# A change to a kernel

A Trainium2 kernel in Tile for eight cores. Each change is traced through the code before it is run; then its result is given, and at the end why.

## The reference

~~~python
import numpy as np
import jax
import jax.numpy as jnp
def _softmax(x, axis=-1):
    return jax.nn.softmax(x, axis=axis)
def _gelu(x):
    return jax.nn.gelu(x, approximate=True)
def _silu(x):
    return jax.nn.silu(x)
def _sigmoid(x):
    return jax.nn.sigmoid(x)
def _layernorm(x, axis=-1, eps=1e-5):
    m = jnp.mean(x, axis=axis, keepdims=True)
    v = jnp.var(x, axis=axis, keepdims=True)
    return (x - m) / jnp.sqrt(v + eps)
def _scatter_add(tgt, idx, src, axis=0):
    return tgt.at[idx].add(src)
def _segment_sum(src, seg, n):
    return jax.ops.segment_sum(src, seg, n)
kernel_name = 'mk_conv_preact_d1_conv_nhwc256_26b083'
def setup_float32(seed: int = 0):
    np.random.seed(seed)
    _w = jnp.asarray
    def _rec_inputs():
        import jax
        import jax.numpy as jnp
        _gk = jax.random.key(0)
        x = -0.0003957 + 1 * jax.random.normal(jax.random.fold_in(_gk, 1), (16, 56, 56, 256), jnp.float32)
        return x
    x = _rec_inputs()
    def _L0_conv_setup():
        import jax, jax.numpy as jnp
        import numpy as np
        def _threshold(w):
            return 0.7 * jnp.mean(jnp.abs(w))
        def _compute_alpha(w):
            t = _threshold(w)
            kept = jnp.where(w > t, w, 0.0) + jnp.where(w < -t, w, 0.0)
            kept_abs = jnp.abs(kept)
            n = jnp.sum((kept_abs > 0).astype(w.dtype))
            return jnp.sum(kept_abs) / n
        def _ternary(w):
            t = _threshold(w)
            return jnp.sign(jnp.sign(w + t) + jnp.sign(w - t))
        key = jax.random.key(0)
        k1, k2 = jax.random.split(key)
        x = jax.random.normal(k1, (16, 56, 56, 256), dtype=jnp.float32)
        W = jax.random.normal(k2, (3, 3, 256, 256), dtype=jnp.float32) * 0.02
        b = jnp.zeros((256,), dtype=jnp.float32)
        return {'x': x, 'W': W, 'b': b}
    _L0_conv_all = _L0_conv_setup()
    _L0_conv_in = {k: v for k, v in _L0_conv_all.items() if k in ('W', 'b', )}
    del _L0_conv_all
    return {
        "x": x,
        "L0_conv_W": _L0_conv_in["W"],
        "L0_conv_b": _L0_conv_in["b"],
    }
def reference_float32(x, L0_conv_W, L0_conv_b):
    import jax
    import jax.numpy as jnp
    def _L0_conv_ref(x, W, b):
        import jax, jax.numpy as jnp
        import numpy as np
        def _threshold(w):
            return 0.7 * jnp.mean(jnp.abs(w))
        def _compute_alpha(w):
            t = _threshold(w)
            kept = jnp.where(w > t, w, 0.0) + jnp.where(w < -t, w, 0.0)
            kept_abs = jnp.abs(kept)
            n = jnp.sum((kept_abs > 0).astype(w.dtype))
            return jnp.sum(kept_abs) / n
        def _ternary(w):
            t = _threshold(w)
            return jnp.sign(jnp.sign(w + t) + jnp.sign(w - t))
        alpha = _compute_alpha(W)
        w_q = alpha * _ternary(W)
        y = jax.lax.conv_general_dilated(x, w_q, window_strides=(1, 1), padding='SAME', dimension_numbers=('NHWC', 'HWIO', 'NHWC'))
        return jax.nn.relu(y + b)
    def _gn(v, G=32, eps=1e-5):
        B_, H_, W_, C_ = v.shape
        g = v.reshape(B_, H_, W_, G, C_ // G)
        m = jnp.mean(g, axis=(1, 2, 4), keepdims=True)
        s = jnp.var(g, axis=(1, 2, 4), keepdims=True)
        return ((g - m) / jnp.sqrt(s + eps)).reshape(v.shape)
    def _ln_c(v, eps=1e-6):
        m = jnp.mean(v, axis=-1, keepdims=True)
        s = jnp.var(v, axis=-1, keepdims=True)
        return (v - m) / jnp.sqrt(s + eps)
    def _ln_t(v, eps=1e-5):
        m = jnp.mean(v, axis=-1, keepdims=True)
        s = jnp.var(v, axis=-1, keepdims=True)
        return (v - m) / jnp.sqrt(s + eps)
    def _to_tokens(v):
        B_, H_, W_, C_ = v.shape
        return v.reshape(B_, H_ * W_, C_)
    def _from_tokens(t, like):
        return t.reshape(like.shape)
    x = x + _L0_conv_ref(_gn(x), L0_conv_W, L0_conv_b)
    return x
_drawn_inputs = setup_float32
def setup_float32(seed=0):
    import zlib
    import numpy as np
    out = dict(_drawn_inputs(seed))
    spreads = {'L0_conv_b': (0.0, 0.1)}
    factors = {}
    for name, (base, spread) in spreads.items():
        noise = np.random.default_rng([zlib.crc32(name.encode()), seed]).standard_normal(out[name].shape)
        drawn = base * np.exp(spread * noise) if base else spread * noise
        out[name] = jnp.asarray(drawn.astype(out[name].dtype))
    for name, factor in factors.items():
        out[name] = (out[name] * factor).astype(out[name].dtype)
    return out
def setup_inputs():
    return {k: jnp.asarray(v).astype(jnp.bfloat16) for k, v in setup_float32(0).items()}
def reference(**inputs):
    out = reference_float32(**{k: v.astype(jnp.float32) for k, v in inputs.items()})
    return jax.tree.map(lambda v: v.astype(jnp.bfloat16), out)
~~~

## The kernel

This version passes the check below.

~~~python
from concourse import bass, mybir
from concourse.libnrt import PhysicalAddress, get_dma_mask_from_physical, logical_to_physical_core_id
BF = mybir.dt.bfloat16
F32 = mybir.dt.float32
ALU = mybir.AluOpType
ACTF = mybir.ActivationFunctionType
AX = mybir.AxisListType
D = 6
LA = 2
NR = 24
HD = (NR - 1) % D
IMG = 1568
CR = 2
WARM = 5
SPLIT = (21, 22)
def input_shard_spec():
    return {"x": (("core_a", "core_b", "hbm"), None, None, None)}
def _phys(base, k, arm):
    return logical_to_physical_core_id(base + k, arm.node_id_4, trn_type="TRN2")
def kernel(tc, ins, outs):
    nc = tc.nc
    x, w, b, out = ins["x"], ins["L0_conv_W"], ins["L0_conv_b"], outs[0]
    pid = nc.sync.partition_id()
    pin = tc.keep_in_program_order
    xf = x.rearrange("b h (w t) c -> (b h w) (t c)", t=2)
    of = out.rearrange("b h (w t) c -> (b h w) (t c)", t=2).rearrange("(s i q) f -> s i q f", s=8, i=2)
    wf = w.rearrange("a b (k p) c -> k p (a b) c", p=128)
    with (
        tc.sbuf_pool(name="big", bufs=1) as big,
        tc.sbuf_pool(name="tmp", bufs=2) as tmp,
        tc.psum_pool(name="pa", bufs=2) as pa,
        tc.psum_pool(name="pb", bufs=2) as pb,
        tc.psum_pool(name="pt", bufs=3) as pt,
        tc.psum_pool(name="pm", bufs=1) as pm,
    ):
        xn = big.tile([128, 2, 12, 516], BF, name="xn")
        xl = big.tile([128, 516], BF, name="xl")
        h = big.tile([128, 2, 4, IMG], BF, name="h")
        V = big.tile([128, 2, 2, 4, 58 * 28], BF, name="V")
        VL = big.tile([128, 8, 3, 64], BF, name="VL")
        wr = big.tile([128, 2, 9, 256], BF, name="wr")
        T = big.tile([128, 2, 3, 3, 256], BF, name="T")
        U12 = big.tile([128, 2, 3, 2, 256], BF, name="U12")
        bb = big.tile([128, 256], BF, name="bb")
        B = big.tile([128, 256], F32, name="B")
        ident = big.tile([128, 128], BF, name="ident")
        identf = big.tile([128, 128], F32, name="identf")
        onesb = big.tile([128, 1], BF, name="onesb")
        onesf = big.tile([128, 128], F32, name="onesf")
        gm = big.tile([128, 128], F32, name="gm")
        recv = [big.tile([128, 7, 512], BF, name=f"recv{d}") for d in range(D)]
        recvl = big.tile([64, 7, 512], BF, name="recvl")
        xh = big.tile([128, 2, 128], BF, name="xh")
        first = big.tile([128, 64], BF, name="first")
        def load(i, t0, n):
            q0 = i * IMG + t0 * 128
            nc.sync.dma_start(out=xn[:, i, t0:t0 + n, 2:514], in_=xf[q0:q0 + n * 128, :].rearrange("(t p) f -> p t f", p=128))
        def load_left(i):
            nc.sync.dma_start(out=xl[32 * i:32 * i + 32, 2:514], in_=xf[i * IMG + 1536:(i + 1) * IMG, :])
        warm = big.tile([128, 512], BF, name="warm")
        nc.vector.memset(warm[:], 0.0)
        nc.vector.memset(xl[:], 0.0)
        load(0, 0, 2)
        for k in range(2):
            nc.sync.dma_start(out=wr[:, k], in_=wf[k])
        load(0, 2, 2)
        load(0, 4, 2)
        load_left(0)
        load(0, 6, 2)
        load(0, 8, 2)
        load(0, 10, 1)
        load(0, 11, 1)
        nc.sync.dma_start(out=bb[:], in_=b[None, :].to_broadcast([128, 256]))
        for par in range(2):
            nc.sync.dma_start_transpose(out=h[:, 1, par::2, :], in_=xf[IMG:2 * IMG, par * 256:par * 256 + 256])
        load(1, 0, 6)
        load(1, 6, 5)
        halves = xn[:, 1, 11, 2:514].rearrange("p (h t c) -> p h t c", h=2, t=2)
        H0 = 11 * 128
        for u in range(2):
            rows = xf[IMG + H0 + 64 * u:IMG + H0 + 64 * u + 64, :].rearrange("p (t s c) -> s p t c", t=2, s=2)
            for s in range(2):
                nc.sync.dma_start(out=halves[64 * s:64 * s + 64, u], in_=rows[s])
        for i in range(2):
            rows = xf[i * IMG + 1536:(i + 1) * IMG, :].rearrange("p (t s c) -> s p t c", t=2, s=2)
            for s in range(2):
                nc.sync.dma_start(out=xh[64 * s + 32 * i:64 * s + 32 * i + 32], in_=rows[s])
        epst = big.tile([128, 1], F32, name="epst")
        nc.vector.memset(epst[:], 1e-5)
        nc.vector.memset(onesf[:], 1.0)
        nc.vector.memset(onesb[:], 1.0)
        tiny = big.tile([128, 1], F32, name="tiny")
        nc.scalar.activation(tiny[:], epst[:], ACTF.Sqrt)
        wu = pa.tile([128, 2, 256], F32, name="A")
        def keep_warm(n):
            for _ in range(n):
                pin(nc.tensor.matmul(wu[:].rearrange("p a c -> p (a c)"), lhsT=warm[:, 0:128], rhs=warm[:], start=True, stop=True))
        keep_warm(WARM)
        wps = pb.tile([128, 4], F32, name="Bp")
        misc = pm.tile([128, 512], F32, name="misc")
        gram, aps = misc[:, 0:258], misc[:, 260:265]
        cnt = pa.tile([128, 2, 256], F32, name="A")
        nps = cnt[:, 0, 0:1]
        def fill(n):
            for _ in range(n):
                pin(nc.tensor.matmul(cnt[:, 1], lhsT=warm[:, 0:128], rhs=warm[:, 0:256], start=False, stop=True, skip_group_check=True))
        mps = [misc[:, 272 + 4 * i:276 + 4 * i] for i in range(2)]
        nc.gpsimd.memset(ident[:], 1.0)
        nc.gpsimd.affine_select(out=ident[:], in_=ident[:], compare_op=ALU.is_equal, fill=0.0, base=0, pattern=[[-1, 128]], channel_multiplier=1)
        nc.gpsimd.memset(identf[:], 1.0)
        nc.gpsimd.affine_select(out=identf[:], in_=identf[:], compare_op=ALU.is_equal, fill=0.0, base=0, pattern=[[-1, 128]], channel_multiplier=1)
        nc.gpsimd.memset(gm[:], -1.0 / (8 * 3136))
        nc.gpsimd.affine_select(out=gm[:], in_=gm[:], compare_op=ALU.is_ge, fill=0.0, base=0, pattern=[[-8, 16], [0, 8]], channel_multiplier=1)
        nc.gpsimd.affine_select(out=gm[:], in_=gm[:], compare_op=ALU.is_ge, fill=0.0, base=7, pattern=[[8, 16], [0, 8]], channel_multiplier=-1)
        nc.gpsimd.memset(xl[:, 0:2], 1.0)
        nc.gpsimd.memset(xl[:, 514:516], 1.0)
        nc.gpsimd.memset(xn[:, 0, :, 0:2], 1.0)
        nc.gpsimd.memset(xn[:, 0, :, 514:516], 1.0)
        Vp = V[:].rearrange("p i k j f -> p (i k j) f")
        nc.gpsimd.memset(Vp[:, 0:8, 0:28], 0.0)
        nc.gpsimd.memset(Vp[:, 0:8, 57 * 28:58 * 28], 0.0)
        ws = big.tile([128, 4], F32, name="ws")
        aw = V[:, 1].rearrange("p k j f -> p (k j f)")[:, 0:4608].rearrange("p (k f) -> p k f", k=2)
        a4 = aw.rearrange("p k (d e c) -> p (k d) e c", e=3, c=256)
        junk = big.tile([128, 1568], BF, name="junk")
        wk = [wr[:, k].rearrange("p a c -> p (a c)") for k in range(2)]
        cut = (1792, 1344)
        nth = big.tile([128, 1], F32, name="nth")
        acc = big.tile([128, 5], F32, name="acc")
        def sgn(k, eng, r):
            pin(eng.tensor_scalar(T[:, k].rearrange("p d e c -> p (d e) c")[:, r], wr[:, k, r], 0.0, 0.5, op0=ALU.is_ge, op1=ALU.subtract))
        tp1 = pt.tile([128, 4, 256], BF, name="tp")
        def weights():
            i16 = mybir.dt.int16
            for k in range(2):
                c = cut[k]
                pin(nc.scalar.activation(aw[:, k, 0:c], wk[k][:, 0:c], ACTF.Abs, accum_out=ws[:, k:k + 1]))
                if k == 0:
                    sgn(0, nc.vector, slice(0, 9))
                pin(nc.vector.tensor_reduce(ws[:, 2 + k:3 + k], wk[k][:, c:2304], axis=AX.X, op=ALU.add, apply_absolute_value=True))
                pin(nc.vector.tensor_scalar(aw[:, k, c:2304].bitcast(i16), wk[k][:, c:2304].bitcast(i16), 0x7FFF, None, op0=ALU.bitwise_and))
            keep_warm(11)
            grams(2)
            pin(nc.tensor.matmul(wps[:], lhsT=onesf[:], rhs=ws[:], start=True, stop=True))
            sgn(1, nc.vector, slice(0, 6))
            grams(3)
            transposes(0, 2, 1, True, tp1)
            pin(nc.vector.tensor_reduce(tot[:], wps[:], axis=AX.X, op=ALU.add))
            pin(nc.vector.tensor_scalar(th[:], tot[:], 0.7 / 589824.0, None, op0=ALU.mult))
            pin(nc.vector.tensor_scalar(nth[:], tot[:], -0.7 / 589824.0, None, op0=ALU.mult))
        th = big.tile([128, 1], F32, name="th")
        tot = big.tile([128, 1], F32, name="tot")
        T4 = T[:].rearrange("p k d e c -> p (k d) e c")
        U4 = U12[:].rearrange("p k d e c -> p (k d) e c")
        a5 = aw.rearrange("p k (d e c) -> p (k d) e c", e=3, c=256)
        scratch = V[:, 1].rearrange("p k j f -> p (k j f)")
        g02 = scratch[:, 4608:7680].rearrange("p (a e c) -> p a e c", e=2, c=256)
        g1 = scratch[:, 7680:9216].rearrange("p (a c) -> p a c", c=256)
        s02 = scratch[:, 9216:10752].rearrange("p (a c) -> p a c", c=256)
        even = slice(0, 3, 2)
        def mask02():
            pin(nc.vector.tensor_scalar(g1, a5[:, :, 1], th[:, 0:1], None, op0=ALU.is_ge))
            pin(nc.vector.tensor_scalar(g02, a5[:, :, even], th[:, 0:1], None, op0=ALU.is_ge))
        def ternary(e, c=slice(0, 6)):
            pin(nc.vector.tensor_tensor(T4[:, c, e], g02[:, c, e // 2], T4[:, c, e], ALU.mult))
        def ternary1(c):
            pin(nc.gpsimd.tensor_tensor(T4[:, c, 1], g1[:, c], T4[:, c, 1], ALU.mult))
        def ssum(c, eng):
            pin(eng.tensor_tensor(s02[:, c], T4[:, c, 0], T4[:, c, 2], ALU.add))
        def count(e):
            mk = (g02[:, :, e // 2] if e != 1 else g1).rearrange("p a (b c) -> p a b c", c=128)
            for n in range(12):
                pin(nc.tensor.matmul(nps, lhsT=mk[:, n // 2, n % 2], rhs=onesb[:], start=(e == 0 and n == 0), stop=(e == 1 and n == 11), skip_group_check=True))
        def kept_sum(n, c0, c1):
            a = aw.rearrange("p k f -> p (k f)")
            dst = U12[:].rearrange("p k d e c -> p (k d e c)") if n == 0 else junk
            pin(nc.scalar.activation(dst[:, 0:c1 - c0], a[:, c0:c1], ACTF.Relu, bias=nth[:, 0:1], accum_out=acc[:, 1 + n:2 + n]))
        def usum(j, c):
            pin(nc.vector.tensor_tensor(U4[:, c, j], s02[:, c], T4[:, c, 1], (ALU.add, ALU.subtract)[j]))
        def rhs_of(j, k, dy):
            if j == 0:
                return T[:, k, dy, 0]
            if j == 3:
                return T[:, k, dy, 2]
            return U12[:, k, dy, j - 1]
        sums = big.tile([128, 2, 2], F32, name="sums")
        sqs = big.tile([128, 2, 4], F32, name="sqs")
        SC = [big.tile([128, 4], F32, name=f"SC{i}") for i in range(2)]
        def nat(i, t):
            if t < 12:
                return xn[:, i, t, 2:514], slice(0, 128), ident[:], 128
            return xl[:, 2:514], slice(0, 128), ident[:, 0:32], 32
        def grams(t):
            src, K, _, _ = nat(0, t)
            for par in range(2):
                for k in range(2):
                    s = src[:, par * 256 + k * 128:par * 256 + k * 128 + 128]
                    first, last = (t == 0 and par == 0), (t == 11 and par == 1)
                    one, g = 257 * k, 1 + 128 * k
                    if par == k:
                        wide = xn[:, 0, t] if t < 12 else xl
                        pin(nc.tensor.matmul(gram[:, 129 * k:129 * k + 129], lhsT=s, rhs=wide[:, 1 + 385 * k:130 + 385 * k], start=first and k == 0, stop=last, skip_group_check=True))
                        continue
                    pin(nc.tensor.matmul(gram[:, g:g + 128], lhsT=s, rhs=s, start=False, stop=last, skip_group_check=True))
                    pin(nc.tensor.matmul(gram[:, one:one + 1], lhsT=s, rhs=onesb[K, :], start=False, stop=last, skip_group_check=True))
        def transposes(i, t0, n, pinned=False, tp=None, at=0):
            if tp is None:
                tp = pt.tile([128, 4, 256], BF, name="tp")
            for tt in range(n):
                src, K, idm, wd = nat(i, t0 + tt)
                for par in range(2):
                    for k in range(2):
                        s = src[:, par * 256 + k * 128:par * 256 + k * 128 + 128]
                        tr = nc.tensor.transpose(tp[:, 2 * k + par, at + tt * 128:at + tt * 128 + wd], s, idm)
                        if pinned:
                            pin(tr)
            return tp, slice(t0 * 128, t0 * 128 + n * wd), n * wd
        def evac_raw(i, got):
            tp, f, wd = got
            pin(nc.scalar.copy(h[:, i, :, f], tp[:, :, 0:wd]))
        def evac_norm(i, got):
            tp, f, wd = got
            for k in range(2):
                pin(nc.scalar.activation(h[:, i, 2 * k:2 * k + 2, f], tp[:, 2 * k:2 * k + 2, 0:wd], ACTF.Identity, scale=SC[i][:, k:k + 1], bias=SC[i][:, 2 + k:3 + k]))
        own_pairs = big.tile([128, 2, 784], F32, name="pairs")
        def pairs(k, g):
            if k:
                return own_pairs[:, g]
            return wr[:, g].rearrange("p a c -> p (a c)").bitcast(F32)[:, 0:784]
        def pool_sum(k, g):
            f = slice(784 * g, 784 * g + 784)
            pin(nc.gpsimd.tensor_tensor(pairs(k, g), h[:, 1, 2 * k, f], h[:, 1, 2 * k + 1, f], ALU.add))
        def pair_moment(k, g):
            pin(nc.scalar.activation(junk[:, 0:784], pairs(k, g), ACTF.Copy, accum_out=sums[:, k, g:g + 1]))
        def square_moment(n):
            k, g = divmod(n, 4)
            src = h[:, 1, 2 * k + g // 2, 784 * (g % 2):784 * (g % 2) + 784]
            pin(nc.scalar.activation(junk[:, 0:784], src, ACTF.Square, accum_out=sqs[:, k, g:g + 1]))
        def stats(i, part=None):
            P = pin
            sc = SC[i]
            if part in (None, 0):
                st = st_t[i]
                if i == 0:
                    P(nc.vector.tensor_copy(st[:, 0:2], gram[:, 0:258:257]))
                    for k in range(2):
                        jk = tmp.tile([128, 128], F32, name="jk")
                        P(nc.vector.scalar_tensor_tensor(out=jk[:], in0=gram[:, 1 + k * 128:129 + k * 128], scalar=1.0, in1=identf[:], op0=ALU.mult, op1=ALU.mult, accum_out=st[:, 2 + k:3 + k]))
                else:
                    P(nc.vector.tensor_reduce(st[:, 0:2], sums[:], axis=AX.X, op=ALU.add))
                    P(nc.vector.tensor_reduce(st[:, 2:4], sqs[:], axis=AX.X, op=ALU.add))
            if part == (5 if i == 0 else 4):
                st = st_t[i]
                P(nc.tensor.matmul(mps[i], lhsT=gm[:], rhs=st[:], start=False, stop=True, skip_group_check=True))
            if part in (None, 1):
                mv = mv_t[i]
                for k in range(2):
                    m = mps[i]
                    P(nc.vector.tensor_scalar(sc[:, k:k + 1], m[:, k:k + 1], m[:, k:k + 1], m[:, 2 + k:3 + k], op0=ALU.mult, op1=ALU.add))
                P(nc.vector.tensor_copy(mv[:], mps[i]))
                P(nc.scalar.activation(sc[:, 0:2], sc[:, 0:2], ACTF.Sqrt, scale=-1.0, bias=epst[:]))
            if part in (None, 2):
                mv = mv_t[i]
                P(nc.vector.reciprocal(sc[:, 0:2], sc[:, 0:2]))
                if i == 1:
                    P(nc.vector.tensor_scalar(sc[:, 0:2], sc[:, 0:2], al[:, 0:1], None, op0=ALU.mult))
                if i == 0:
                    alpha(0)
                    scale_head((0,))
                P(nc.vector.tensor_tensor(sc[:, 2:4], mv[:, 0:2], sc[:, 0:2], ALU.mult))
        st_t = [big.tile([128, 4], F32, name=f"st{i}") for i in range(2)]
        mv_t = [big.tile([128, 4], F32, name=f"mv{i}") for i in range(2)]
        head = big.tile([128, 2, 168], F32, name="head")
        bias2x = big.tile([128, 2], F32, name="bias2x")
        def raw_head():
            P = lambda ins: pin(ins)
            r, ro = slice(0, 6), slice(1, 7)
            e, o = h5[:, 0, 0, :, r], h5[:, 0, 1, :, r]
            ef, off = h4[:, 0, 0, :, 0:168], h4[:, 0, 1, :, 0:168]
            P(nc.gpsimd.tensor_tensor(V5[:, 0, 0, :, ro][:, :, :, 1:28], o[:, :, :, 0:27], o[:, :, :, 1:28], ALU.subtract))
            P(nc.gpsimd.tensor_tensor(V5[:, 0, 3, :, ro][:, :, :, 0:27], e[:, :, :, 0:27], e[:, :, :, 1:28], ALU.subtract))
            P(nc.gpsimd.tensor_tensor(V[:, 0, :, 2, 28:196], off, ef, ALU.subtract))
            P(nc.gpsimd.tensor_tensor(head[:], ef, off, ALU.add))
        def edge_head(j):
            for k in range(2):
                e, o = h5[:, 0, 0, k, 0:6], h5[:, 0, 1, k, 0:6]
                if j == 0:
                    pin(nc.vector.tensor_scalar(V5[:, 0, 0, k, 1:7, 0:1], o[:, :, 0:1], mv_t[0][:, k:k + 1], -1.0, op0=ALU.add, op1=ALU.mult))
                else:
                    pin(nc.scalar.activation(V5[:, 0, 3, k, 1:7, 27:28], e[:, :, 27:28], ACTF.Identity, bias=mv_t[0][:, k:k + 1]))
        def scale_head(js):
            for k in range(2):
                sc = SC[0][:, k:k + 1]
                if js == (1,):
                    pin(nc.gpsimd.tensor_scalar(V[:, 0, k, 1, 28:196], head[:, k], sc, bias2x[:, k:k + 1], op0=ALU.mult, op1=ALU.add))
                else:
                    v = V[:, 0, k, js[0]:js[-1] + 1, 28:196]
                    pin(nc.vector.tensor_scalar(v, v, sc, None, op0=ALU.mult))
        def norm(i, f0, f1, P=lambda ins: ins, ks=(0, 1)):
            for k in ks:
                hk = h[:, i, 2 * k:2 * k + 2, f0:f1]
                pin(nc.scalar.activation(hk, hk, ACTF.Identity, scale=SC[i][:, k:k + 1], bias=SC[i][:, 2 + k:3 + k]))
        h5 = h[:].rearrange("p i (k e) (r c) -> p i e k r c", e=2, c=28)
        h4 = h[:].rearrange("p i (k e) f -> p i e k f", e=2)
        V5 = V[:].rearrange("p i k j (r c) -> p i j k r c", c=28)
        def borders(i, r0, r1):
            r, ro = slice(r0, r1), slice(r0 + 1, r1 + 1)
            e, o = h5[:, i, 0, :, r], h5[:, i, 1, :, r]
            pin(nc.gpsimd.tensor_scalar(V5[:, i, 0, :, ro][:, :, :, 0:1], o[:, :, :, 0:1], -1.0, None, op0=ALU.mult))
            pin(nc.gpsimd.tensor_copy(V5[:, i, 3, :, ro][:, :, :, 27:28], e[:, :, :, 27:28]))
        def wino_pool(i, r0, r1, P=lambda ins: ins):
            f, fo = slice(r0 * 28, r1 * 28), slice(r0 * 28 + 28, r1 * 28 + 28)
            ef, off = h4[:, i, 0, :, f], h4[:, i, 1, :, f]
            P(nc.gpsimd.tensor_tensor(V[:, i, :, 1, fo], ef, off, ALU.add))
            P(nc.gpsimd.tensor_tensor(V[:, i, :, 2, fo], off, ef, ALU.subtract))
        late = []
        def drain():
            for op in late:
                op()
            late.clear()
        def wino(i, r0, r1, js=(0, 3, 1, 2), P=lambda ins: ins, edges=True):
            r, ro = slice(r0, r1), slice(r0 + 1, r1 + 1)
            f, fo = slice(r0 * 28, r1 * 28), slice(r0 * 28 + 28, r1 * 28 + 28)
            e, o = h5[:, i, 0, :, r], h5[:, i, 1, :, r]
            ef, off = h4[:, i, 0, :, f], h4[:, i, 1, :, f]
            v = [V5[:, i, j, :, ro] for j in range(4)]
            for j in js:
                if j == 0:
                    P(nc.vector.tensor_tensor(v[0][:, :, :, 1:28], o[:, :, :, 0:27], o[:, :, :, 1:28], ALU.subtract))
                    if edges:
                        late.append(lambda: P(nc.vector.tensor_scalar(v[0][:, :, :, 0:1], o[:, :, :, 0:1], -1.0, None, op0=ALU.mult)))
                elif j == 3:
                    P(nc.vector.tensor_tensor(v[3][:, :, :, 0:27], e[:, :, :, 0:27], e[:, :, :, 1:28], ALU.subtract))
                    if edges:
                        late.append(lambda: P(nc.vector.tensor_copy(v[3][:, :, :, 27:28], e[:, :, :, 27:28])))
                elif j == 1:
                    P(nc.vector.tensor_tensor(V[:, i, :, 1, fo], ef, off, ALU.add))
                else:
                    P(nc.vector.tensor_tensor(V[:, i, :, 2, fo], off, ef, ALU.subtract))
        def left(i):
            Vi = V[:, i].rearrange("p k j f -> p (k j) f")
            for dy in range(3):
                dst, src = VL[:, :, dy, 32 * i:32 * i + 32], Vi[:, :, 1536 + dy * 28:1568 + dy * 28]
                if i == 0:
                    pin(nc.scalar.activation(dst, src, ACTF.Identity, scale=al[:, 0:1]))
                else:
                    pin(nc.scalar.copy(dst, src))
        al = big.tile([128, 2], F32, name="al")
        nk = big.tile([128, 2], F32, name="nk")
        rc = big.tile([128, 2], F32, name="rc")
        def alpha(step):
            if step == 0:
                pin(nc.vector.tensor_copy(acc[:, 0:1], nps))
                pin(nc.vector.tensor_scalar(acc[:, 4:5], nps, th[:, 0:1], None, op0=ALU.mult))
            elif step == 1:
                pin(nc.tensor.matmul(aps, lhsT=onesf[:], rhs=acc[:], start=False, stop=True, skip_group_check=True))
            elif step == 2:
                pin(nc.vector.tensor_copy(nk[:, 0:1], aps[:, 0:1]))
                pin(nc.vector.tensor_reduce(nk[:, 1:2], aps[:, 1:5], axis=AX.X, op=ALU.add))
            else:
                pin(nc.vector.reciprocal(rc[:], nk[:]))
                pin(nc.vector.tensor_scalar(B[:], bb[:], nk[:, 0:1], rc[:, 1:2], op0=ALU.mult, op1=ALU.mult))
                pin(nc.gpsimd.tensor_scalar(al[:, 0:1], nk[:, 1:2], rc[:, 0:1], 2.0, op0=ALU.mult, op1=ALU.mult))
        ps = {}
        p3 = {}
        def mm(i, t, js, P=lambda ins: ins):
            M = 128 if t < 12 else 64
            if (i, t) not in ps:
                ps[i, t] = (pa.tile([128, 2, 256], F32, name="A"), pt.tile([128, 2, 256], F32, name="tp") if (i, t) == (0, 1) else pb.tile([128, 2, 256], F32, name="Bp"))
            A, Bp = ps[i, t]
            if (i, t) not in p3:
                p3[i, t] = pt.tile([128, 2, 256], F32, name="tp") if (i, t) > (0, 1) else Bp
            last = p3[i, t]
            for j in js:
                dst = (Bp[:M, 0], A[:M, 0], A[:M, 1], last[:M, 1])[j]
                for n in range(6):
                    k, dy = divmod(n, 3)
                    lhsT = V[:, i, k, j, t * 128 + dy * 28:t * 128 + dy * 28 + 128]
                    P(nc.tensor.matmul(dst, lhsT=lhsT, rhs=rhs_of(j, k, dy), start=(n == 0), stop=(n == 5)))
        def evac(i, t, P=lambda ins: ins):
            M = 128 if t < 12 else 64
            A, Bp = ps[i, t]
            m1 = tmp.tile([128, 256], F32, name="m1")
            p = tmp.tile([128, 256], F32, name="p")
            q = tmp.tile([128, 256], F32, name="q")
            y = tmp.tile([128, 512], F32, name="y")
            r = tmp.tile([128, 512], BF, name="r")
            P(nc.vector.tensor_tensor(m1[:M], A[:M, 0], B[:M], ALU.add))
            drain()
            P(nc.vector.tensor_tensor(p[:M], m1[:M], A[:M, 1], ALU.add))
            P(nc.vector.tensor_tensor(q[:M], m1[:M], A[:M, 1], ALU.subtract))
            for e, u, op in ((0, p, ALU.add), (1, q, ALU.subtract)):
                c = slice(256 * e, 256 * e + 256)
                P(nc.vector.scalar_tensor_tensor(out=y[:, c], in0=u[:], scalar=0.5, in1=(Bp, p3[i, t])[e][:, e], op0=ALU.mult, op1=op))
                P(nc.scalar.activation(r[:, c], y[:, c], ACTF.Relu, scale=al[:, 0:1]))
            xr = xn[:, i, t, 2:514] if t < 12 else xl[:, 2:514]
            return lambda: P(nc.vector.tensor_tensor(xr, r[:M], xr, ALU.add))
        def mm_half(u):
            A = pa.tile([128, 2, 256], F32, name="A")
            Bp = pb.tile([128, 2, 256], F32, name="Bp")
            C = pt.tile([128, 2, 256], F32, name="tp")
            banks = (Bp[:, 0], A[:, 0], A[:, 1], C[:, 1])
            for j in (1, 2, 0, 3):
                if j == 1:
                    for s in range(2):
                        pin(nc.tensor.matmul(banks[1][64 * s:64 * s + 64, 0:128], lhsT=first[:], rhs=bb[:, 128 * s:128 * s + 128], start=True, stop=False))
                for n in range(6):
                    dy, k = divmod(n, 2)
                    f = H0 + 64 * u + dy * 28
                    lhsT = V[:, 1, k, j, f:f + 64] if u < 2 else VL[:, 4 * k + j, dy]
                    for s in range(2):
                        o = banks[j][64 * s:64 * s + 64, 0:128]
                        pin(nc.tensor.matmul(o, lhsT=lhsT, rhs=rhs_of(j, k, dy)[:, 128 * s:128 * s + 128], start=(n == 0 and j != 1), stop=(n == 5)))
            return banks
        def evac_scaled(banks, bias, w):
            m1 = tmp.tile([128, 256], F32, name="m1")
            p = tmp.tile([128, 256], F32, name="p")
            q = tmp.tile([128, 256], F32, name="q")
            y = tmp.tile([128, 2, 256], F32, name="y")
            if bias is None:
                pin(nc.scalar.copy(m1[:, 0:w], banks[1][:, 0:w]))
            else:
                pin(nc.vector.tensor_tensor(m1[:, 0:w], banks[1][:, 0:w], bias[:], ALU.add))
            drain()
            pin(nc.vector.tensor_tensor(p[:, 0:w], m1[:, 0:w], banks[2][:, 0:w], ALU.add))
            pin(nc.vector.tensor_tensor(q[:, 0:w], m1[:, 0:w], banks[2][:, 0:w], ALU.subtract))
            for e, u, op in ((0, p, ALU.add), (1, q, ALU.subtract)):
                pin(nc.vector.scalar_tensor_tensor(out=y[:, e, 0:w], in0=u[:, 0:w], scalar=0.5, in1=banks[3 * e][:, 0:w], op0=ALU.mult, op1=op))
                yield e, y[:, e, 0:w]
        def evac_full(t):
            A, Bp = ps[1, t]
            r = tmp.tile([128, 2, 256], BF, name="r")
            xr = xn[:, 1, t, 2:514].rearrange("p (e c) -> p e c", e=2)
            (e0, y0), (e1, y1) = evac_scaled((Bp[:, 0], A[:, 0], A[:, 1], p3[1, t][:, 1]), bb, 256)
            pin(nc.scalar.activation(r[:, 0], y0, ACTF.Relu))
            pin(nc.vector.scalar_tensor_tensor(out=xr[:, 1], in0=y1, scalar=0.0, in1=xr[:, 1], op0=ALU.max, op1=ALU.add))
            pin(nc.vector.tensor_tensor(xr[:, 0], r[:, 0], xr[:, 0], ALU.add))
        def evac_split(cc, t):
            A, Bp = ps[1, t]
            xr = xn[:, 1, t, 2:514].rearrange("p (e c) -> p e c", e=2)
            for e, y in evac_scaled((Bp[:, 0], A[:, 0], A[:, 1], p3[1, t][:, 1]), bb, 256):
                pin(nc.vector.scalar_tensor_tensor(out=xr[:, e], in0=y, scalar=0.0, in1=xr[:, e], op0=ALU.max, op1=ALU.add))
                send_part(cc, 12 + t, e)
        def evac_half(u, banks):
            r = tmp.tile([128, 2, 256], BF, name="r")
            xr, xo = half_x(u), half_out(u).rearrange("p (t s c) -> p s t c", t=2, s=2)
            for e, y in evac_scaled(banks, None, 128):
                if u < 2:
                    pin(nc.scalar.activation(r[:, e, 0:128], y, ACTF.Relu))
                else:
                    for s in range(2):
                        z = slice(64 * s, 64 * s + 64)
                        pin(nc.vector.scalar_tensor_tensor(out=xo[:, s, e], in0=y[z], scalar=0.0, in1=xr[z, e], op0=ALU.max, op1=ALU.add))
            if u < 2:
                for s in range(2):
                    z = slice(64 * s, 64 * s + 64)
                    pin(nc.vector.tensor_tensor(xo[:, s], r[z, :, 0:128], xr[z], ALU.add))
        def half_out(u):
            if u < 2:
                return wr[64 * u:64 * u + 64, 0, 0:2].rearrange("p a c -> p (a c)")
            return wr[0:64, 0, 2:4].rearrange("p a c -> p (a c)")
        def half_x(u):
            return halves[:, u] if u < 2 else xh[:]
        def half_recv(u):
            return recv[HD][64 * u:64 * u + 64] if u < 2 else recvl[:]
        def send_half(cc, u):
            credits = cc.sems[D + 2:]
            sem = (cc.sems[HD], cc.sems[D + 1], cc.sems[D])[u]
            xo, into = half_out(u), half_recv(u)
            for arm in tc.SwitchCoreId([mybir.EngineType.Pool]):
                rank = arm.logical % 8
                base = arm.logical - rank
                me = arm.pa.phys
                ph0 = _phys(base, 0, arm)
                if rank == 0:
                    total = sum(bin(get_dma_mask_from_physical(_phys(base, k, arm), me)).count("1") for k in range(1, 8))
                    cc.wait_inc(sem, total, acquire=[into])
                else:
                    p0 = PhysicalAddress.from_phys(ph0, node_id=arm.node_id_4)
                    m = get_dma_mask_from_physical(me, ph0)
                    if u == 0:
                        cc.wait_inc(credits[HD], CR, block_collective=True)
                    cc.remote_dma(into[:, rank - 1], xo, remote_sem=sem, pid=p0.pnc, routing_id=p0.rid, dma_engine_mask=m)
            pieces = [(1, H0 + 64 * u, 64, 0)] if u < 2 else [(j, 1536, 32, 32 * j) for j in range(2)]
            for j, q0, n, o in pieces:
                nc.sync.dma_start(out=of[0, j, q0:q0 + n, :], in_=xo[o:o + n], cond=(pid == 0))
            for j, q0, n, o in pieces:
                nc.sync.dma_start(out=of[1:8, j, q0:q0 + n, :].rearrange("s p f -> p s f"), in_=into[o:o + n], cond=(pid == 0))
        def send_part(cc, rr, e):
            credits = cc.sems[D + 2:]
            d = rr % D
            t = rr - 12
            sem = cc.sems[d] if e == 0 else cc.sems[2 * D + 2 + SPLIT.index(rr)]
            c = slice(256 * e, 256 * e + 256)
            mine, into = xn[:, 1, t, 2 + 256 * e:258 + 256 * e], recv[d][:, :, c]
            for arm in tc.SwitchCoreId([mybir.EngineType.Pool]):
                rank = arm.logical % 8
                base = arm.logical - rank
                me = arm.pa.phys
                ph0 = _phys(base, 0, arm)
                if rank == 0:
                    total = sum(bin(get_dma_mask_from_physical(_phys(base, k, arm), me)).count("1") for k in range(1, 8))
                    g = (rr + LA) % D
                    if e == 0 and rr + LA < NR:
                        cc.remote_sem_update_broadcast(credits[g], release=[recv[g][:]])
                        cc.wait_inc(credits[g], CR, acquire=[recv[g][:]])
                    cc.wait_inc(sem, total, acquire=[into])
                else:
                    p0 = PhysicalAddress.from_phys(ph0, node_id=arm.node_id_4)
                    m = get_dma_mask_from_physical(me, ph0)
                    if e == 0:
                        cc.wait_inc(credits[d], CR, block_collective=True)
                    cc.remote_dma(recv[d][:, rank - 1, c], mine, remote_sem=sem, pid=p0.pnc, routing_id=p0.rid, dma_engine_mask=m)
            q = slice(t * 128, t * 128 + 128)
            nc.sync.dma_start(out=of[0, 1, q, c], in_=mine, cond=(pid == 0))
            nc.sync.dma_start(out=of[1:8, 1, q, c].rearrange("s p f -> p s f"), in_=into, cond=(pid == 0))
        def send(cc, rr):
            recv_sems, credits = cc.sems[:D], cc.sems[D + 2:]
            d = rr % D
            i, t = divmod(rr, 12)
            for arm in tc.SwitchCoreId([mybir.EngineType.Pool]):
                rank = arm.logical % 8
                base = arm.logical - rank
                me = arm.pa.phys
                ph0 = _phys(base, 0, arm)
                if rank == 0:
                    total = sum(bin(get_dma_mask_from_physical(_phys(base, k, arm), me)).count("1") for k in range(1, 8))
                    if rr == 0:
                        cc.wait_entry_barrier(synchronizes=[recv[0][:]])
                    g = (rr + LA) % D
                    if D <= rr + LA < NR:
                        cc.remote_sem_update_broadcast(credits[g], release=[recv[g][:]])
                        cc.wait_inc(credits[g], CR, acquire=[recv[g][:]])
                    cc.wait_inc(recv_sems[d], total, acquire=[recv[d][:]])
                else:
                    p0 = PhysicalAddress.from_phys(ph0, node_id=arm.node_id_4)
                    m = get_dma_mask_from_physical(me, ph0)
                    if rr >= D:
                        cc.wait_inc(credits[d], CR, block_collective=True)
                    cc.remote_dma(recv[d][:, rank - 1], xn[:, i, t, 2:514], remote_sem=recv_sems[d], pid=p0.pnc, routing_id=p0.rid, dma_engine_mask=m)
            q = slice(t * 128, t * 128 + 128)
            nc.sync.dma_start(out=of[0, i, q, :], in_=xn[:, i, t, 2:514], cond=(pid == 0))
            nc.sync.dma_start(out=of[1:8, i, q, :].rearrange("s p f -> p s f"), in_=recv[d][:], cond=(pid == 0))
        g0 = transposes(0, 0, 2, True)
        for t in range(2):
            grams(t)
        tp0 = g0[0]
        pin(nc.scalar.copy(h[:, 0, :, 0:168], tp0[:, :, 0:168]))
        raw_head()
        weights()
        for t in (4, 5, 12, 6, 7, 8, 9, 10, 11):
            grams(t)
        kept_sum(0, 0, 3072)
        kept_sum(1, 3072, 3968)
        mask02()
        sgn(1, nc.vector, slice(6, 9))
        ternary1(slice(0, 3))
        ternary1(slice(3, 6))
        ternary(0)
        ternary(2, slice(0, 1))
        transposes(0, 3, 1, True, tp1, 128)
        q1 = (tp1, slice(256, 512), 256)
        stats(0, 0)
        count(0)
        count(2)
        stats(0, 5)
        ternary(2, slice(1, 5))
        ssum(slice(0, 3), nc.gpsimd)
        count(1)
        stats(0, 1)
        ssum(slice(3, 4), nc.gpsimd)
        edge_head(0)
        edge_head(3)
        q2 = transposes(0, 4, 2, True, pb.tile([128, 4, 256], BF, name="Bp"))
        q3 = transposes(0, 6, 2, True)
        stats(0, 2)
        pin(nc.vector.tensor_scalar(bias2x[:], SC[0][:, 2:4], 2.0, None, op0=ALU.mult))
        scale_head((2, 3))
        ternary(2, slice(5, 6))
        ssum(slice(4, 6), nc.vector)
        usum(0, slice(0, 3))
        scale_head((1,))
        for k in range(2):
            pin(nc.scalar.activation(h[:, 0, 2 * k:2 * k + 2, 168:256], tp0[:, 2 * k:2 * k + 2, 168:256], ACTF.Identity, scale=SC[0][:, k:k + 1], bias=SC[0][:, 2 + k:3 + k]))
        evac_norm(0, q1)
        kept_sum(2, 3968, 4608)
        borders(0, 6, 11)
        pin(nc.gpsimd.memset(recvl[:, 0, 0:2], 0.0))
        usum(0, slice(3, 6))
        usum(1, slice(0, 3))
        usum(1, slice(3, 6))
        q4 = pa.tile([128, 4, 256], BF, name="A")
        transposes(0, 8, 1, True, q4)
        mm(0, 0, (0, 3), pin)
        transposes(0, 9, 1, True, q4, 128)
        q4 = (q4, slice(1024, 1280), 256)
        mm(0, 0, (1,), pin)
        evac_norm(0, q4)
        evac_norm(0, q2)
        wino(0, 6, 11, (0, 3), pin, False)
        rows1 = [(7 * c, 7 * c + 7) for c in range(8)]
        with tc.collective(replica_groups=[list(range(8))], shared_outs=[*[r[:] for r in recv], recvl[:]], sems=2 * D + 2 + len(SPLIT)) as cc:
            mm(0, 0, (2,), pin)
            alpha(1)
            alpha(2)
            wino_pool(0, 6, 11, pin)
            alpha(3)
            wino_pool(0, 11, 15, pin)
            wino_pool(0, 15, 20, pin)
            mm(0, 1, (0, 3, 1, 2), pin)
            nc.gpsimd.memset(Vp[:, 8:16, 0:28], 0.0)
            nc.gpsimd.memset(Vp[:, 8:16, 57 * 28:58 * 28], 0.0)
            def bias2():
                nc.gpsimd.tensor_scalar(bb[:], bb[:], 2.0, None, op0=ALU.mult)
                nc.gpsimd.memset(first[:], 0.0)
                nc.gpsimd.memset(first[0:1], 1.0)
            def fold(c, js=(0, 3)):
                return (1, *rows1[c], js)
            dve = {0: (0, 11, 15, (0, 3)), 1: (0, 15, 20, (0, 3)), 2: (0, 20, 25, (0, 3)), 3: (0, 25, 29, (0, 3)),
                   4: (0, 29, 38, (0, 3)), 5: (0, 38, 47, (0, 3)), 6: (0, 47, 56, (0, 3)),
                   9: fold(0), 10: fold(1), 11: fold(2), 12: fold(3), 13: fold(4), 15: fold(5), 17: fold(6), 19: fold(7)}
            pool = {0: (0, 20, 25), 1: (0, 25, 29), 2: (0, 29, 38), 4: (0, 38, 47), 6: (0, 47, 56)}
            pool.update({r: (1, *rows1[c]) for c, r in enumerate((8, 9, 10, 11, 12, 13, 14, 16))})
            norms = {8: (0,), 9: (1, 2), 10: (3,), 11: (4,), 12: (5,), 13: (6,), 14: (7,)}
            sets = {0: 5, 3: 6}
            squares = {2: (0, 1, 2), 3: (3, 4), 4: (5, 6), 5: (7,)}
            halfsums = {4: ((1, 0),), 5: ((1, 1),), 6: ((0, 0), (0, 1))}
            pairings = {2: (1,), 4: (0,)}
            def after(rr):
                for c in norms.get(rr, ()):
                    norm(1, 28 * rows1[c][0], 28 * rows1[c][1])
                if rr == 3:
                    bias2()
                if rr in pool:
                    wino_pool(*pool[rr])
                for k in pairings.get(rr, ()):
                    pool_sum(k, 0)
                    pool_sum(k, 1)
            for t in range(12):
                if t > 1:
                    mm(0, t, (1, 2, 0, 3), pin)
                    if t == 8:
                        stats(1, 4)
                if t in sets:
                    got = transposes(0, 2 * sets[t], 2 if sets[t] < 6 else 1, True)
                add = evac(0, t, pin)
                if t == 0:
                    evac_norm(0, q3)
                if t == 8:
                    stats(1, 1)
                if t == 0:
                    got5 = got
                elif t in sets:
                    evac_norm(0, got)
                if t == 1:
                    evac_norm(0, got5)
                for n in squares.get(t, ()):
                    square_moment(n)
                for kg in halfsums.get(t, ()):
                    pair_moment(*kg)
                if t in dve:
                    wino(*dve[t], P=pin)
                if t == 7:
                    stats(1, 0)
                add()
                if t == 8:
                    stats(1, 2)
                send(cc, t)
                after(t)
            for t in range(11):
                mm(1, t, (1, 2, 0, 3), pin)
                if 12 + t in SPLIT:
                    evac_split(cc, t)
                else:
                    evac_full(t)
                if 12 + t in dve:
                    wino(*dve[12 + t], P=pin)
                if 12 + t not in SPLIT:
                    send(cc, 12 + t)
                after(12 + t)
                if t == 1:
                    left(0)
                if t == 9:
                    left(1)
            for u in range(3):
                evac_half(u, mm_half(u))
                send_half(cc, u)
~~~

## The check

Each version is built for the chip and then run in the instruction-level simulator with its race detector on. The run must end, and the outputs must be finite and agree with the reference within bounds. A version can fail by a data race, a semaphore race, a deadlock, NaN or inf, wrong values, a read of memory that it has not written, or a refusal by the build. The simulator fills memory that was never written with NaN and refuses most reads of bytes that still belong to an earlier tile. Tile gives a tile its slot at its first write; tiles of one tag take their slots in the order in which the code first writes them, while other ready work may be reordered; a deadlock over slots is found when the kernel is built.

## Change 1, to the kernel above

~~~diff
--- before.py
+++ after.py
@@ -12,7 +12,7 @@
 IMG = 1568
 CR = 2
 WARM = 5
-SPLIT = (21, 22)
+SPLIT = (18, 19, 20, 21, 22)
 def input_shard_spec():
     return {"x": (("core_a", "core_b", "hbm"), None, None, None)}
 def _phys(base, k, arm):
@@ -262,12 +262,14 @@
             if part in (None, 2):
                 mv = mv_t[i]
                 P(nc.vector.reciprocal(sc[:, 0:2], sc[:, 0:2]))
-                if i == 1:
-                    P(nc.vector.tensor_scalar(sc[:, 0:2], sc[:, 0:2], al[:, 0:1], None, op0=ALU.mult))
+                shift = lambda: P(nc.vector.tensor_tensor(sc[:, 2:4], mv[:, 0:2], sc[:, 0:2], ALU.mult))
                 if i == 0:
                     alpha(0)
                     scale_head((0,))
-                P(nc.vector.tensor_tensor(sc[:, 2:4], mv[:, 0:2], sc[:, 0:2], ALU.mult))
+                    shift()
+                else:
+                    late.append(lambda: P(nc.vector.tensor_scalar(sc[:, 0:2], sc[:, 0:2], al[:, 0:1], None, op0=ALU.mult)))
+                    later.append(shift)
         st_t = [big.tile([128, 4], F32, name=f"st{i}") for i in range(2)]
         mv_t = [big.tile([128, 4], F32, name=f"mv{i}") for i in range(2)]
         head = big.tile([128, 2, 168], F32, name="head")
@@ -314,10 +316,11 @@
             P(nc.gpsimd.tensor_tensor(V[:, i, :, 1, fo], ef, off, ALU.add))
             P(nc.gpsimd.tensor_tensor(V[:, i, :, 2, fo], off, ef, ALU.subtract))
         late = []
-        def drain():
-            for op in late:
+        later = []
+        def drain(ops=late):
+            for op in ops:
                 op()
-            late.clear()
+            ops.clear()
         def wino(i, r0, r1, js=(0, 3, 1, 2), P=lambda ins: ins, edges=True):
             r, ro = slice(r0, r1), slice(r0 + 1, r1 + 1)
             f, fo = slice(r0 * 28, r1 * 28), slice(r0 * 28 + 28, r1 * 28 + 28)
@@ -388,6 +391,9 @@
             P(nc.vector.tensor_tensor(m1[:M], A[:M, 0], B[:M], ALU.add))
             drain()
             P(nc.vector.tensor_tensor(p[:M], m1[:M], A[:M, 1], ALU.add))
+            if later:
+                drain(later)
+                norm(1, 28 * rows1[0][0], 28 * rows1[0][1])
             P(nc.vector.tensor_tensor(q[:M], m1[:M], A[:M, 1], ALU.subtract))
             for e, u, op in ((0, p, ALU.add), (1, q, ALU.subtract)):
                 c = slice(256 * e, 256 * e + 256)
@@ -444,7 +450,8 @@
         def evac_half(u, banks):
             r = tmp.tile([128, 2, 256], BF, name="r")
             xr, xo = half_x(u), half_out(u).rearrange("p (t s c) -> p s t c", t=2, s=2)
-            for e, y in evac_scaled(banks, None, 128):
+            parts = evac_scaled(banks, None, 128)
+            for e, y in parts if u < 2 else list(parts):
                 if u < 2:
                     pin(nc.scalar.activation(r[:, e, 0:128], y, ACTF.Relu))
                 else:
@@ -621,7 +628,7 @@
                    9: fold(0), 10: fold(1), 11: fold(2), 12: fold(3), 13: fold(4), 15: fold(5), 17: fold(6), 19: fold(7)}
             pool = {0: (0, 20, 25), 1: (0, 25, 29), 2: (0, 29, 38), 4: (0, 38, 47), 6: (0, 47, 56)}
             pool.update({r: (1, *rows1[c]) for c, r in enumerate((8, 9, 10, 11, 12, 13, 14, 16))})
-            norms = {8: (0,), 9: (1, 2), 10: (3,), 11: (4,), 12: (5,), 13: (6,), 14: (7,)}
+            norms = {9: (1,), 10: (2,), 11: (3,), 12: (4, 5), 13: (6,), 14: (7,)}
             sets = {0: 5, 3: 6}
             squares = {2: (0, 1, 2), 3: (3, 4), 4: (5, 6), 5: (7,)}
             halfsums = {4: ((1, 0),), 5: ((1, 1),), 6: ((0, 0), (0, 1))}
~~~

### Trace

1. The hunks, in order.
 - `SPLIT` grows from (21, 22) to (18, 19, 20, 21, 22). It touches `sems=2 * D + 2 + len(SPLIT)`, the choice between `evac_split` and `evac_full`, and `recv[0..4]`.
 - `stats(1, 2)` keeps the reciprocal. The multiply by `al` is put in `late` and the shift in `later`.
 - `later` is added, and `drain` takes a list.
 - `evac` drains `later` after `p` and then calls `norm` on image 1 rows 0 to 7.
 - `evac_half` makes a list of the parts for u = 2.
 - `norms` loses key 8; now 9:(1,), 10:(2,), 11:(3,), 12:(4,5), 13:(6,), 14:(7,).

2. Semaphore indices. The total is 12 + 2 + 5 = 19, indices 0 to 18. Receive semaphores are 0..5, half-send semaphores 7 and 6 plus `cc.sems[HD]` = 5, and credits are 8..13. `cc.sems[2 * D + 2 + SPLIT.index(rr)]` gives 14, 15, 16, 17, 18 for rr = 18..22. Does any overlap a credit? Credits are indexed by d or g, at most 5, so they end at 13. Each of 14..18 is used by one round only. No overlap.

3. Credits at the newly split rounds. At rr = 18, e = 0, rank 0 has g = 20 % 6 = 2 and broadcasts with `release=[recv[g][:]]`; the readers of recv[2] are the output DMAs of rr = 14, written earlier. rr = 19 gives g = 3, rr = 20 gives 4, rr = 21 gives 5 (used by `send_half` u = 0), rr = 22 gives none because 24 < 24 is false. `send` grants the same set. A sender consumes `credits[d]` once, at e = 0, before both DMAs. The e = 0 DMA raises sems[0] at rr = 18; its earlier user, rr = 12, was waited for by rank 0 before credit 0 was issued at rr = 16. The e = 1 DMA lands in the other 256 columns under its own semaphore, and `wait_inc(sem, total, acquire=[into])` precedes the output DMA of those columns. Closed.

4. Data of the split rounds. `evac_split` at t = 6 reads `ps[1, 6]` and `p3[1, 6]`, made by `mm(1, 6, ...)`. It writes `xr[:, e]` = xn columns 2+256e to 258+256e, exactly `mine`. DVE takes one PSUM tensor per instruction: y is built from SBUF `u` and a bank, then the last operation has two SBUF tensors, both starting at partition 0. Legal. At t = 7, `wino(*dve[19])` now follows the send instead of preceding it; it writes V for rows 49 to 56, first needed at t = 10 (1280 + 184 = 1464 > 1400), and its edges drain in the evacuation at t = 8. Closed.

5. Deferred statistics. At t = 8 the sequence is: `mm`, `stats(1, 4)`, `evac(0, 8)`, `stats(1, 1)`, `add()`, `stats(1, 2)`. During `evac(0, 8)`, `later` is still empty, so no norm happens there. After `stats(1, 2)`, `late` holds the multiply by `al` and `later` holds the shift. At t = 9, `evac(0, 9)` emits m1, the multiply, p, the shift, then `norm(1, 0, 196)`. Does the shift see the scaled value? The multiply precedes it in trace order, and the tile dependency on `sc[:, 0:2]` carries it. `rows1` is assigned before any `evac` call, and `drain(ops=late)` binds the same list that `wino` appends to. For i = 0, `shift()` runs at once, in its old place. These names are sound.

6. Who reads h of image 1 after the move? `norm` writes h in place, so every V-builder must come after it in trace order. Chunk by chunk:
 - The DVE folds: 9:fold(0) is written after `evac(0, 9)`; fold(1) at 10 follows norms[9]; fold(2) at 11 follows norms[10]; fold(3) at 12 follows norms[11]; fold(4) at 13 and fold(5) at 15 follow norms[12]; fold(6) at 17 and fold(7) at 19 follow norms 13 and 14. Good.
 - The Pool transforms: `pool.update({r: (1, *rows1[c]) for c, r in enumerate((8, 9, 10, 11, 12, 13, 14, 16))})` is unchanged. Chunk 1 at 9, 2 at 10, 3 at 11, 4 at 12 and 5 at 13 come after their norm in `after`; chunk 6 at 14 follows norms[13], and chunk 7 at 16 follows norms[14].
 - Chunk 0 is at key 8: pool[8] = (1, 0, 7).

7. Does chunk 0 get its norm before `after(8)`? In `after(8)`, `norms.get(8, ())` is now empty, and `if rr in pool: wino_pool(*pool[rr])` runs `wino_pool(1, 0, 7)`. It reads `h4[:, 1, 0, :, 0:196]` and `h4[:, 1, 1, :, 0:196]` and writes `V[:, 1, :, 1, 28:224]` and `V[:, 1, :, 2, 28:224]`. The only norm of those columns is written one tile later, inside `evac(0, 9)`. The dependency is therefore a read followed by a write: Tile makes the norm wait for the Pool read. The Pool instructions see raw transposed x. Since every access is ordered, no race arises; the order is simply the wrong one.

8. Is V rebuilt later for those rows? `fold(0)` is `(1, 0, 7, (0, 3))`, which covers j = 0 and j = 3 only. No other `wino_pool` names image 1 rows 0 to 7. The memsets of `Vp[:, 8:16, ...]` touch only border rows. So `mm(1, 0, ...)` and `mm(1, 1, ...)` multiply raw planes for j = 1 and 2, and normalised planes for j = 0 and 3.

9. Size of the error. The norm scale for image 1 is rstd times `al`, with `al` = 2 × kept sum / count. Weights have spread 0.02 and the threshold is about 0.011, so the mean kept magnitude is about 0.025 and `al` about 0.05. x has near unit variance. The raw j = 1 and 2 planes are about 20 times too large, and `evac_full` applies no further scale to image 1. The correct convolution term is of order 1, so these contributions are of order 20 in output rows 0 to 7 of image 1 on every core. Everything stays finite: h was fully written by the transposing loads.

10. `evac_half` for u = 2. `list(parts)` emits both y halves before the consumers. Both lie in one tile `y[:, e, 0:w]` at different e, so neither is overwritten. `r` is allocated and not written for u = 2. The bias None path still gives m1 by the ScalarE copy. Closed.

11. Weighing. The split rounds, semaphore counts, late lists and half evacuation close. One certain fault remains: `wino_pool(1, 0, 7)` at rr = 8 comes before the norm of its input on every schedule, because its trace position makes it a read of the old values. Finite, badly scaled outputs in the first rows of the second image are expected, with the run itself ending normally.

Verdict before the run: it gives wrong values (chance of passing: 3 in 100).

### Result

The version gave wrong values.

~~~text
AssertionError: relative error 2.565138e+00 > 2e-2
assert 2.565138050308915 < 0.02
~~~

## Trying a fix

Step 7 found this fault: `wino_pool(1, 0, 7)` runs at key 8, before the norm moved into `evac(0, 9)`. The error 2.565138 against 0.02 fits raw j = 1 and 2 planes. Chunk 0's Pool transform must move to key 9; each later chunk then takes its own key.

~~~diff
--- before.py
+++ after.py
@@ -628,5 +628,5 @@
                    9: fold(0), 10: fold(1), 11: fold(2), 12: fold(3), 13: fold(4), 15: fold(5), 17: fold(6), 19: fold(7)}
             pool = {0: (0, 20, 25), 1: (0, 25, 29), 2: (0, 29, 38), 4: (0, 38, 47), 6: (0, 47, 56)}
-            pool.update({r: (1, *rows1[c]) for c, r in enumerate((8, 9, 10, 11, 12, 13, 14, 16))})
+            pool.update({r: (1, *rows1[c]) for c, r in enumerate((9, 10, 11, 12, 13, 14, 15, 16))})
             norms = {9: (1,), 10: (2,), 11: (3,), 12: (4, 5), 13: (6,), 14: (7,)}
             sets = {0: 5, 3: 6}
~~~

With keys 9 to 16 every chunk follows its norm: chunk 0 after `evac(0, 9)`, the others after norms at 9 to 14. Matmuls first read chunk 0 at round 12, chunk 1 at 13, chunk 2 at 14, chunk 3 at 16, chunk 4 at 17, chunk 5 at 19, chunk 6 at 20 and chunk 7 at 22, all after their transforms. No tile or semaphore is added. A fault in the wider split could still be hidden, but its counts close. Chance of passing: 90 in 100.

The patched version passed the check.

The run confirms that moving chunk 0 behind its norm gives right values; the patched version was not run on a chip. The patch cures the fault. "must move to key 9" is too strong: the transform only has to follow the norm inside `evac(0, 9)`. The Pool transforms of chunks 1 to 6 are now written one round later than in change 1, although their norms did not require it; chunk 7 stays at 16.

## Why change 1 failed

The rule is that dependencies follow the order in which the instructions are written, so an in-place producer written after its reader gives that reader the old data. Before the change, `norms` had `8: (0,)`, and `after` runs its norms before `wino_pool`. A chip would compute the same wrong values, because the program itself orders the read first (not run).

The trace in hindsight. Steps 6 and 7 decided it, by taking the Pool keys one at a time and finding chunk 0 at round 8 with its norm at tile 9; step 8 showed that nothing rebuilds planes 1 and 2.

Step 8 is too wide in one place: it says `mm(1, 0, ...)` and `mm(1, 1, ...)` "multiply raw planes for j = 1 and 2". `mm(1, 1)` reads V columns 128 to 312, and only those below 224 are raw; chunk 1, from 224 on, is built after its norm.

Step 4 also has a false detail: V for rows 49 to 56 is not "first needed at t = 10". `left(1)`, written at t = 9, already reads V columns from 1536 on. The closure still holds, because `wino(*dve[19])` is written at t = 7 and its edges at t = 8. The patched version leaves chunk 7's Pool transform at round 16, before `left(1)` at round 21.

The patched version keeps the five split rounds, the 19 semaphores, the deferred lists and the listed half evacuation, so the result supports the closures in steps 2 to 5 and 10 for the simulator.

To carry over. When an in-place producer is moved later in a hand-written schedule, check each consumer table on every engine, here both `dve` and `pool`, for an entry that is now written before it.
